# A change to a kernel

A Trainium2 kernel in raw Bass. Each change is traced through the code before it is run; then its result is given, and at the end why.

## The inputs

From the reference program:

~~~python
kernel_name = 'mk_seq_preln_d1_jaxref_r8_2ebc8a'
_drawn_inputs = setup_inputs
def setup_inputs(seed: int=0):
    np.random.seed(seed)
    _w = jnp.asarray
    def _L0_attn_setup():
        import jax, jax.numpy as jnp
        import numpy as np
        HIDDEN = 256
        N_HEADS = 16
        HEAD_DIM = HIDDEN // N_HEADS
        def rotate_half(x):
            x1, x2 = jnp.split(x, 2, axis=-1)
            return jnp.concatenate([-x2, x1], axis=-1)
        key = jax.random.key(seed)
        k0, k1, k2, k3, k4 = jax.random.split(key, 5)
        B, S = (1, 256)
        scale = 1.0 / np.sqrt(HIDDEN)
        return {'hidden_states': jax.random.normal(k0, (B, S, HIDDEN), dtype=jnp.float32), 'Wq': jax.random.normal(k1, (HIDDEN, HIDDEN), dtype=jnp.float32) * scale, 'Wk': jax.random.normal(k2, (HIDDEN, HIDDEN), dtype=jnp.float32) * scale, 'Wv': jax.random.normal(k3, (HIDDEN, HIDDEN), dtype=jnp.float32) * scale, 'Wo': jax.random.normal(k4, (HIDDEN, HIDDEN), dtype=jnp.float32) * scale, 'gate': jnp.zeros((1, N_HEADS, 1, 1), dtype=jnp.float32)}
    _L0_attn_in = _L0_attn_setup()
    def _L0_ffn_setup():
        import jax, jax.numpy as jnp
        import numpy as np
        B, S, D, H = (4, 256, 256, 1024)
        def fwht(x):
            orig_shape = x.shape
            n = orig_shape[-1]
            x = x.reshape(-1, n)
            h = 1
            while h < n:
                xb = x.reshape(-1, n // (2 * h), 2, h)
                a = xb[:, :, 0, :]
                b = xb[:, :, 1, :]
                x = jnp.stack([a + b, a - b], axis=2).reshape(-1, n)
                h *= 2
            scale = jnp.asarray(1.0 / np.sqrt(n), dtype=x.dtype)
            return (x * scale).reshape(orig_shape)
        key = jax.random.key(seed)
        kx, k1, k2, k3 = jax.random.split(key, 4)
        x = jax.random.normal(kx, (B, S, D), dtype=jnp.float32)
        W1 = jax.random.normal(k1, (H, D), dtype=jnp.float32) * (1.0 / np.sqrt(D))
        W2 = jax.random.normal(k2, (D, H), dtype=jnp.float32) * (1.0 / np.sqrt(H))
        W3 = jax.random.normal(k3, (H, D), dtype=jnp.float32) * (1.0 / np.sqrt(D))
        return {'x': x, 'W1': W1, 'W2': W2, 'W3': W3}
    _L0_ffn_in = _L0_ffn_setup()
    _d = {'L0_attn_hidden_states': _L0_attn_in['hidden_states'], 'L0_attn_Wq': _L0_attn_in['Wq'], 'L0_attn_Wk': _L0_attn_in['Wk'], 'L0_attn_Wv': _L0_attn_in['Wv'], 'L0_attn_Wo': _L0_attn_in['Wo'], 'L0_attn_gate': _L0_attn_in['gate'], 'L0_ffn_W1': _L0_ffn_in['W1'], 'L0_ffn_W2': _L0_ffn_in['W2'], 'L0_ffn_W3': _L0_ffn_in['W3']}
    _x0 = _d['L0_attn_hidden_states']
    _d['L0_attn_hidden_states'] = jax.random.normal(jax.random.fold_in(jax.random.key(seed), 1), (4, 256, 256), dtype=_x0.dtype)
    del _x0
    return _d
def setup_inputs(seed=0):
    import zlib
    import numpy as np
    out = dict(_drawn_inputs(seed))
    spreads = {'L0_attn_gate': (0.0, 2.0)}
    factors = {}
    for name, (base, spread) in spreads.items():
        noise = np.random.default_rng([zlib.crc32(name.encode()), seed]).standard_normal(out[name].shape)
        drawn = base * np.exp(spread * noise) if base else spread * noise
        out[name] = jnp.asarray(drawn.astype(out[name].dtype))
    for name, factor in factors.items():
        out[name] = (out[name] * factor).astype(out[name].dtype)
    return out
~~~

## The kernel

This version passes the check below. Parts that the changes do not touch are left out, as marked.

~~~python
from contextlib import ExitStack
import numpy as np
import concourse.bass as bass
from concourse import mybir
F32 = mybir.dt.float32
F32R = mybir.dt.float32r
ALU = mybir.AluOpType
ACT = mybir.ActivationFunctionType
AX = mybir.AxisListType
P = 128
NB, S, D = 4, 256, 256
NH, HD = 16, 16
FF = 1024
TT = S // P
DC = D // P
FC = FF // P
NG = NH // 4
HH = NH // DC
STRIP = 32
VW = HD + 1
MAXROW = 64
EPS = 1e-5
SCALE = HD ** -0.5
C_ID, C_HAD, C_COS, C_SIN, C_MASK = 0, P, 2 * P, 2 * P + S, 2 * P + 2 * S
NCONST = C_MASK + HH
# ... lines 26 to 40 left out
def build(nc, x, wqT, wkT, wvT, woT, gate, w1T, w3T, w2T, const, out):
    with ExitStack() as ctx:
        def sb(name, shape, dt=F32):
            return ctx.enter_context(nc.sbuf_tensor(name, shape, dt))
        def sem(name):
            return ctx.enter_context(nc.semaphore(name))
        def bank(name):
            return ctx.enter_context(nc.psum_tensor(name, [P, 2, 256], F32))
# ... lines 49 to 110 left out
        parts = nc.dram_tensor("parts", [NB, 2, DC, 2, P, S], F32, kind="Internal").ap()
# ... lines 112 to 133 left out
        ROUNDS = range(-1, NB + 1)
        def chunk(b, c):
            return FC * b + c if 0 <= b < NB else None
        def chunk_bank(n):
            return (exp_bank if n % FC in (7, 0, 1, 2) else score_bank)[n % 2]
        def has(b):
            return 0 <= b < NB
        PIECES = (slice(0, 2), slice(2, 3), slice(3, 4))
        NP = len(PIECES)
        LN_ORDER = []
# ... lines 144 to 149 left out
        LN = {key: n for n, key in enumerate(LN_ORDER)}
        def xn_read(n):
            which, b = LN_ORDER[n]
            return (hT_ps if which == 1 else h2T_ps), b + 1
        @block.sync
        def _(sp):
            def xv(ap, b):
                return ap[b].rearrange("(t p) d -> p t d", p=P)
# ... lines 158 to 172 left out
            def write_parts(b, c):
                for half, (t, ready) in enumerate(((part_hi, part_hi_s), (part_lo, part_lo_s))):
                    sp.wait_ge(ready, DC * b + c + 1)
                    sp.dma_start(parts[b, half, c].rearrange("m p n -> p m n"), t[:, c].bitcast(F32)).then_inc(parts_out[c], 16)
            def load_stacks(b, c):
                sp.wait_ge(parts_out[c], 32 * (b + 1))
                if b == 0:
                    sp.wait_ge(stack_zero, 2)
                else:
                    sp.wait_ge(exp_ps, NH * (b - 1) + HH * (c + 1))
                for m, stack, slots in ((0, q_stack, (0, 1, 0)), (1, k_stack, (0, 0, 1))):
                    for s, half in enumerate(slots):
                        sp.dma_start(stack[HD * s:HD * s + HD, HH * c:HH * c + HH, :].bitcast(F32),
                                     parts[b, half, c, m].rearrange("(h d) n -> d h n", d=HD)).then_inc(stack_in[c], 16)
            def load_max(b):
                sp.wait_ge(nm_lo_s, b + 1)
                sp.dma_start(q_stack[MAXROW + 1:MAXROW + 2, :, :].rearrange("o h (t n) -> o (h t) n", t=TT).bitcast(F32),
                             nmT_lo[:].bitcast(F32)).then_inc(maxrow_in, 16)
            def store(b):
                sp.wait_ge(y_s, b + 1)
                sp.dma_start(xv(out, b), xs[:, b]).then_inc(y_out, 16)
# ... lines 194 to 209 left out
        def _(act):
# ... lines 211 to 218 left out
            def evac_hT(b):
                act.wait_ge(hT_ps, b + 1)
                if b >= 1:
                    act.wait_ge(v_ps, b)
                act.activation(hT_hi[:], misc_bank[0][:], ACT.Copy).then_inc(hT_hi_s, 1)
            def split_parts(b, c):
                act.wait_ge(rope_sum, DC * b + c + 1)
                if b >= 1:
                    act.wait_ge(parts_out[c], 32 * b)
                act.activation(part_hi[:, c], roped[:, c], ACT.Copy).then_inc(part_hi_s, 1)
            def evac_v(b):
                act.wait_ge(v_ps, b + 1)
                if b < 2:
                    act.wait_ge(v_const, 4)
                else:
                    act.wait_ge(pv_group, NG * (b - 1))
                act.activation(v_strips[b % 2][:, :, :, 0:HD],
                               misc_bank[0][:].rearrange("p t (h e) -> p t h e", e=HD), ACT.Copy).then_inc(v_sb, 1)
            def exp_elu(b):
                act.wait_ge(neg_s, b + 1)
                act.activation(elu, elu, ACT.Exp).then_inc(elu_s, 1)
            def evac_kfT(b):
                act.wait_ge(kfT_ps, b + 1)
                if b >= 1:
                    act.wait_ge(mem_ps, b)
                act.activation(kfT[:], misc_bank[0][:], ACT.Copy).then_inc(kfT_sb, 1)
            def evac_lin(b, u):
                act.wait_ge(lin_ps, 2 * b + u + 1)
                if b == 0:
                    act.wait_ge(w1_lo_s, 1)
                else:
                    act.wait_ge(comb_s, NP * b)
                act.activation(lin[:, 2 * u:2 * u + 2, :], misc_bank[u][:], ACT.Copy).then_inc(lin_sb, 1)
            def split_max(b):
                act.wait_ge(maxT_ps, b + 1)
                if b >= 1:
                    act.wait_ge(maxrow_in, 32 * b)
                act.activation(nmT_hi[:], pv_bank[0:TT * NH, 0, 0:P], ACT.Copy, scale=-1.0).then_inc(nm_hi_s, 1)
                act.wait_ge(nm_hi_s, b + 1)
                act.dma_start(q_stack[MAXROW:MAXROW + 1, :, :].rearrange("o h (t n) -> o (h t) n", t=TT).bitcast(F32),
                              nmT_hi[:].bitcast(F32)).then_inc(maxrow_in, 16)
            def exp_head(b, h):
                act.wait_ge(exp_ps, NH * b + h + 1)
                if NH * b + h >= 8:
                    act.wait_ge(pv_group, (NH * b + h - 8) // 4 + 1)
                act.activation(prob[:, h % 8], exp_bank[h % 2][:], ACT.Exp, scale=SCALE).then_inc(prob_s, 1)
            def evac_att(b, u):
                gs = PIECES[u]
                act.wait_ge(pv_group, NG * b + gs.stop)
                if b >= 1:
                    act.wait_ge(wo_ps, b)
                src = (pv_bank[:], pv_bank[:, 0:1], misc_bank[1][:, 0:1])[u]
                act.activation(att[:, gs, :], src, ACT.Copy).then_inc(att_sb, 1)
            def evac_h2T(b):
                act.wait_ge(h2T_ps, b + 1)
                if b >= 1:
                    act.wait_ge(up_ps, FC * b)
                act.activation(h2T_hi[:], pv_bank[:], ACT.Copy).then_inc(h2T_hi_s, 1)
            def ffn_tanh(n):
                act.wait_ge(up_ps, n + 1)
                if n == 0:
                    act.wait_ge(w1_lo_s, 1)
                if n >= 3:
                    act.wait_ge(hid_hi_s, n - 2)
                    act.wait_ge(hid_lo_s, n - 2)
                act.activation(ffn_work[n % 3], chunk_bank(n)[:, 0, :], ACT.Tanh, scale=0.5).then_inc(tanh_s, 1)
            def split_hid(n):
                act.wait_ge(hid_s, n + 1)
                if n >= 3:
                    act.wait_ge(down_ps, n - 2)
                act.activation(hid_hi[:, n % 3, :], ffn_work[n % 3], ACT.Copy).then_inc(hid_hi_s, 1)
            def ffn_step(n):
                if n is not None:
                    ffn_tanh(n)
                    if n % FC >= 1:
                        split_hid(n - 1)
            def split_wide(m):
                act.wait_ge(w13_in[m], 16)
                act.activation(w13_hi[:, m], wide_raw[:, m], ACT.Copy).then_inc(w13_hi_s, 1)
            def evac_hadamard(u):
                act.wait_ge(had_ps, u + 1)
                act.activation(w2_raw[:, 2 * u:2 * u + 2, :], exp_bank[u % 2][:], ACT.Copy, scale=1.0 / 64).then_inc(had_sb, 1)
            def split_w2():
                act.wait_ge(fly, 6)
                act.activation(w2_hi[:], w2_b, ACT.Copy).then_inc(w2_hi_s, 1)
            evac_hT(0)
            for m in range(2):
                split_wide(m)
            for r in ROUNDS:
                if has(r + 1):
                    split_parts(r + 1, 0)
                if has(r - 2):
                    ffn_tanh(chunk(r - 2, 7))
                if has(r + 1):
                    split_parts(r + 1, 1)
                if has(r - 2):
                    split_hid(chunk(r - 2, 7))
                if has(r - 1):
                    evac_h2T(r - 1)
                if has(r + 1):
                    evac_v(r + 1)
                if r < 0:
                    evac_hT(1)
                    evac_hadamard(0)
                    evac_hadamard(1)
                    exp_elu(0)
                    evac_hadamard(2)
                    evac_hadamard(3)
                    evac_kfT(0)
                    continue
                ffn_step(chunk(r - 1, 0))
                ffn_step(chunk(r - 1, 1))
                ffn_step(chunk(r - 1, 2))
                if has(r):
                    split_max(r)
                    evac_lin(r, 0)
                    evac_lin(r, 1)
                ffn_step(chunk(r - 1, 3))
                for h in range(NH):
                    if has(r):
                        exp_head(r, h)
                    if h in (2, 6, 12):
                        ffn_step(chunk(r - 1, {2: 4, 6: 5, 12: 6}[h]))
                    if h == 5 and has(r + 1):
                        exp_elu(r + 1)
                    if h == 8 and has(r + 2):
                        evac_hT(r + 2)
                    if h == 11 and has(r):
                        evac_att(r, 0)
                    if h == 14 and has(r - 1):
                        if r == NB:
                            ffn_tanh(chunk(r - 1, 7))
                        split_hid(chunk(r - 1, 6))
                if has(r):
                    evac_att(r, 1)
                if has(r + 1):
                    evac_kfT(r + 1)
                if has(r):
                    evac_att(r, 2)
                if r == 0:
                    split_w2()
            split_hid(chunk(NB - 1, 7))
        @block.gpsimd
        def _(pool):
            pool.memset(mhalf[:], -0.5).then_inc(mhalf_set, 1)
            pool.memset(q_stack[:].bitcast(F32), 0.0).then_inc(stack_zero, 1)
            def ln_power(n):
                if n == 0:
                    pool.wait_ge(mhalf_set, 1)
                pool.wait_ge(ln_ve, n + 1)
                if n >= 1:
                    pool.wait_ge(ln_xn, TT * n)
                pool.tensor_tensor(rstd[:], var_eps[:], mhalf[:], ALU.pow).then_inc(ln_rstd, 1)
            def rope_sums(b, c):
                pool.wait_ge(feat_s, b)
                pool.wait_ge(part_hi_s, DC * b)
                pool.wait_ge(part_lo_s, DC * b)
                pool.wait_ge(rope_prod, 4 * b + 2 * c + 2)
                pool.tensor_tensor(roped[:, c], prod[:, 2 * c], prod[:, 2 * c + 1],
                                   (ALU.subtract, ALU.add)[c]).then_inc(rope_sum, 1)
            def low_parts(b):
                for c in range(DC):
                    pool.wait_ge(part_hi_s, DC * b + c + 1)
                    pool.wait_ge(parts_out[c], 32 * b)
                    pool.tensor_tensor(part_lo[:, c], roped[:, c], part_hi[:, c].bitcast(F32), ALU.subtract).then_inc(part_lo_s, 1)
            def negative_part(b):
                pool.wait_ge(rope_sum, DC * (b + 1))
                pool.tensor_scalar(elu, roped[:], 0.0, None, ALU.min).then_inc(neg_s, 1)
            def hid_low(n):
                if n is None:
                    return
                pool.wait_ge(hid_hi_s, n + 1)
                if n >= 3:
                    pool.wait_ge(down_ps, n - 2)
                pool.tensor_tensor(hid_lo[:, n % 3, :], ffn_work[n % 3], hid_hi[:, n % 3, :].bitcast(F32),
                                   ALU.subtract).then_inc(hid_lo_s, 1)
            def norm_linear(b):
                pool.wait_ge(rden_s, (NP + 1) * b + 1)
                v = lin.rearrange("p g n -> p (g n)")
                pool.tensor_tensor(v, v, rden, ALU.mult).then_inc(norm_lin, 1)
            ln_power(0)
            pool.memset(k_stack[:].bitcast(F32), 0.0).then_inc(k_zero, 1)
            pool.wait_ge(k_zero, 1)
            pool.memset(k_stack[MAXROW:MAXROW + 2].bitcast(F32), 1.0).then_inc(stack_zero, 1)
            pool.wait_ge(stack_zero, 2)
            ln_power(1)
            pool.memset(wo[:], 0.0).then_inc(wo_zero, 1)
            pool.wait_ge(w13_hi_s, 2)
            pool.tensor_tensor(w13_lo[:, 1], wide_raw[:, 1], w13_hi[:, 1].bitcast(F32), ALU.subtract).then_inc(w3_lo_s, 1)
            for r in range(0, NB + 1):
                if has(r + 1):
                    rope_sums(r + 1, 0)
                if has(r - 1):
                    ln_power(LN[(2, r - 1)])
                if has(r + 1):
                    rope_sums(r + 1, 1)
                hid_low(chunk(r - 2, 7))
                if has(r + 1):
                    low_parts(r + 1)
                    negative_part(r + 1)
                hid_low(chunk(r - 1, 0))
                hid_low(chunk(r - 1, 1))
                for c in range(2, FC if r == NB else FC - 1):
                    hid_low(chunk(r - 1, c))
                    if c == 3 and has(r + 2):
                        ln_power(LN[(1, r + 2)])
                    if c == 3 and has(r):
                        norm_linear(r)
                if r == 0:
                    pool.wait_ge(w2_hi_s, 1)
                    pool.tensor_tensor(w2_lo[:], w2_b, w2_hi[:].bitcast(F32), ALU.subtract).then_inc(w2_lo_s, 1)
        @block.vector
        def _(dve):
            def zeros_and_ones():
                for k in range(2):
                    dve.memset(v_strips[k][:], 0.0).then_inc(v_const, 1)
                dve.memset(mem[:], 0.0).then_inc(mem_zero, 1)
                dve.wait_ge(v_const, 2)
                for k in range(2):
                    dve.memset(v_strips[k][:, :, :, HD:VW], 1.0).then_inc(v_const, 1)
            def ln_statistics(n):
                which, b = LN_ORDER[n]
                if which == 1:
                    dve.wait_ge(x_in[b], 16)
                else:
                    dve.wait_ge(x2_s, b + 1)
                if n >= 1:
                    dve.wait_ge(ln_mv, TT * n)
                for tt in range(TT):
                    dve.bn_stats(stats[:, tt, :], xs[:, b, tt, :]).then_inc(ln_stats, 1)
                if n >= 1:
                    dve.wait_ge(ln_xn, TT * n)
                for tt in range(TT):
                    dve.wait_ge(ln_stats, TT * n + tt + 1)
                    dve.bn_aggr(mv[:, tt, :], stats[:, tt, :]).then_inc(ln_mv, 1)
                dve.wait_ge(ln_mv, TT * (n + 1))
                if n >= 1:
                    dve.wait_ge(ln_rstd, n)
                dve.tensor_scalar(var_eps[:], mv[:, :, 1], EPS, None, ALU.add).then_inc(ln_ve, 1)
            def ln_normalise(n):
                which, b = LN_ORDER[n]
                dve.wait_ge(ln_rstd, n + 1)
                if n >= 1:
                    dve.wait_ge(*xn_read(n - 1))
                for tt in range(TT):
                    dve.tensor_scalar(xn[:, tt, :], xs[:, b, tt, :], mv[:, tt, 0:1], rstd[:, tt:tt + 1],
                                      ALU.subtract, ALU.mult).then_inc(ln_xn, 1)
            def low_hT(b):
                dve.wait_ge(hT_hi_s, b + 1)
                dve.tensor_tensor(hT_lo[:], misc_bank[0][:], hT_hi[:].bitcast(F32), ALU.subtract).then_inc(hT_lo_s, 1)
            def low_h2T(b):
                dve.wait_ge(h2T_hi_s, b + 1)
                dve.tensor_tensor(h2T_lo[:], pv_bank[:], h2T_hi[:].bitcast(F32), ALU.subtract).then_inc(h2T_lo_s, 1)
            def row_maxima(b, heads):
                for h in heads:
                    n = NH * b + h
                    dve.wait_ge(score_ps, n + 1)
                    if h == 0 and b >= 1:
                        dve.wait_ge(maxT_ps, b)
                    dve.tensor_reduce(rowmax[:, h, :], score_bank[h % 2][:], AX.X, ALU.max).then_inc(rowmax_s, 1)
            def rope_product(b, k):
                if b == 0:
                    dve.wait_ge(const_in, 16)
                else:
                    dve.wait_ge(rope_sum, 2 * b)
                    dve.wait_ge(feat_s, b)
                dve.wait_ge(qk_ps, 2 * (b + 1))
                c, table = ((0, cos2), (1, sin2), (1, cos2), (0, sin2))[k]
                dve.tensor_tensor(prod[:, k], misc_bank[c][:], table, ALU.mult).then_inc(rope_prod, 1)
            def first_rope_sums():
                for c, op in enumerate((ALU.subtract, ALU.add)):
                    dve.wait_ge(rope_prod, 2 * c + 2)
                    dve.tensor_tensor(roped[:, c], prod[:, 2 * c], prod[:, 2 * c + 1], op).then_inc(rope_sum, 1)
            def first_low_parts():
                for c in range(DC):
                    dve.wait_ge(part_hi_s, c + 1)
                    dve.tensor_tensor(part_lo[:, c], roped[:, c], part_hi[:, c].bitcast(F32), ALU.subtract).then_inc(part_lo_s, 1)
            def first_negative_part():
                dve.wait_ge(rope_sum, DC)
                dve.tensor_scalar(elu, roped[:], 0.0, None, ALU.min).then_inc(neg_s, 1)
            def features(b):
                dve.wait_ge(elu_s, b + 1)
                if b >= 1:
                    dve.wait_ge(lin_ps, 2 * b)
                dve.scalar_tensor_tensor(out=feat[:].rearrange("p c m n -> p (c m n)"),
                                         in0=roped[:].rearrange("p c m n -> p (c m n)"), scalar=1.0,
                                         in1=elu.rearrange("p c m n -> p (c m n)"),
                                         op0=ALU.add, op1=ALU.max).then_inc(feat_s, 1)
            def memory_strips(b):
                dve.wait_ge(mem_ps, b + 1)
                if b == 0:
                    dve.wait_ge(mem_zero, 1)
                else:
                    dve.wait_ge(lin_ps, 2 * b)
                for c in range(DC):
                    dve.tensor_tensor(mem[:, c, :, 0:VW],
                                      misc_bank[0][:, c, 0:HH * VW].rearrange("p (h e) -> p h e", e=VW),
                                      mask, ALU.mult).then_inc(mem_sb, 1)
            def weights(b, use):
                n = (NP + 1) * b + use
                groups = slice(0, NG) if use == 0 else PIECES[use - 1]
                cols = slice(groups.start * S, groups.stop * S)
                blocks = den_cols[:, cols].rearrange("p (k n) -> p k n", n=STRIP)
                if use == 0:
                    dve.wait_ge(lin_sb, 2 * (b + 1))
                    src = lin
                    if b == 0:
                        dve.wait_ge(gate_s, 3)
                        dve.wait_ge(fly, 6)
                        dve.wait_ge(had_ps, 4)
                    else:
                        dve.wait_ge(ginv_s, n)
                        dve.wait_ge(norm_att, NP * b)
                else:
                    dve.wait_ge(att_sb, NP * b + use)
                    src = att[:, groups, :]
                    dve.wait_ge(inv_s, n)
                dve.transpose(den_cols[:, cols], src.rearrange("p g n -> p (g n)")).then_inc(dencol_s, 1)
                dve.wait_ge(dencol_s, n + 1)
                if n >= 1:
                    dve.wait_ge(ginv_s, n)
                dve.reciprocal(inv[:, groups].rearrange("p g k -> p (g k)"), blocks[:, :, HD]).then_inc(inv_s, 1)
                dve.wait_ge(inv_s, n + 1)
                if n >= 1:
                    dve.wait_ge(rden_s, n)
                gw = gate2[:, 1 if use == 0 else 0, groups]
                width = [P, groups.stop - groups.start, S // STRIP]
                dve.tensor_tensor(ginv[:, groups], inv[:, groups], gw.unsqueeze(2).broadcast_to(width), ALU.mult).then_inc(ginv_s, 1)
                dve.wait_ge(ginv_s, n + 1)
                if use > 0:
                    dve.wait_ge(norm_lin, b + 1)
                full = [P, width[1] * width[2], STRIP]
                dve.transpose(rden[:, cols].rearrange("p (k n) -> p k n", n=STRIP),
                              ginv[:, groups].rearrange("p g k -> p (g k)").unsqueeze(2).broadcast_to(full)).then_inc(rden_s, 1)
            def combine(b, u):
                weights(b, u + 1)
                dve.wait_ge(rden_s, (NP + 1) * b + u + 2)
                gs = PIECES[u]
                piece = att[:, gs, :].rearrange("p g n -> p (g n)")
                dve.tensor_tensor(piece, piece, rden[:, gs.start * S:gs.stop * S], ALU.mult).then_inc(norm_att, 1)
                dve.wait_ge(norm_att, NP * b + u + 1)
                dve.wait_ge(norm_lin, b + 1)
                dve.tensor_tensor(piece, piece, lin[:, gs, :].rearrange("p g n -> p (g n)"), ALU.add).then_inc(comb_s, 1)
            def first_residual(b):
                dve.wait_ge(wo_ps, b + 1)
                dve.tensor_tensor(xs[:, b], xs[:, b], pv_bank[:], ALU.add).then_inc(x2_s, 1)
            def low_max(b):
                dve.wait_ge(nm_hi_s, b + 1)
                if b >= 1:
                    dve.wait_ge(maxrow_in, 32 * b)
                dve.scalar_tensor_tensor(out=nmT_lo[:], in0=pv_bank[0:TT * NH, 0, 0:P], scalar=-1.0,
                                         in1=nmT_hi[:].bitcast(F32), op0=ALU.mult, op1=ALU.subtract).then_inc(nm_lo_s, 1)
            def ffn_gate(n):
                if n is None:
                    return
                work = ffn_work[n % 3]
                dve.wait_ge(tanh_s, n + 1)
                dve.scalar_tensor_tensor(out=work, in0=work, scalar=1.0, in1=chunk_bank(n)[:, 0, :],
                                         op0=ALU.add, op1=ALU.mult).then_inc(gated_s, 1)
                dve.wait_ge(gated_s, n + 1)
                dve.tensor_tensor(work, work, chunk_bank(n)[:, 1, :], ALU.mult).then_inc(hid_s, 1)
            def second_residual(b):
                dve.wait_ge(down_ps, FC * (b + 1))
                dve.wait_ge(ln_xn, TT * (LN[(2, b)] + 1))
                dve.tensor_tensor(xs[:, b], xs[:, b], down_bank[:], ALU.add).then_inc(y_s, 1)
            def gate_weights():
                dve.wait_ge(gate_exp, 1)
                dve.tensor_scalar(gsum[:], gexp[:], 1.0, None, ALU.add).then_inc(gate_s, 1)
                dve.wait_ge(gate_s, 1)
                dve.reciprocal(gate2[:, 1], gsum[:]).then_inc(gate_s, 1)
                dve.wait_ge(gate_s, 2)
                dve.tensor_scalar(gate2[:, 0], gate2[:, 1], -1.0, 1.0, ALU.mult, ALU.add).then_inc(gate_s, 1)
            def butterfly(s):
                if s == 0:
                    dve.wait_ge(had_sb, 4)
                    dve.wait_ge(w3_lo_s, 1)
                else:
                    dve.wait_ge(fly, 2 * s)
                src, dst = ((w2_raw, w2_b), (w2_b, w2_raw), (w2_raw, w2_b))[s]
                i, o = (v.rearrange("p (o k i) n -> p o k (i n)", k=2, i=4 >> s) for v in (src, dst))
                for k, op in enumerate((ALU.add, ALU.subtract)):
                    dve.tensor_tensor(o[:, :, k], i[:, :, 0], i[:, :, 1], op).then_inc(fly, 1)
            zeros_and_ones()
            ln_statistics(0)
            ln_normalise(0)
            for m in range(3):
                dve.wait_ge(wqkv_hi_s, m + 1)
                dve.tensor_tensor(wqkv_lo[:, m], wqkv_raw[:, m], wqkv_hi[:, m].bitcast(F32), ALU.subtract).then_inc(wqkv_lo_s, 1)
                if m == 0:
                    low_hT(0)
            ln_statistics(1)
            for k in range(4):
                rope_product(0, k)
            first_rope_sums()
            ln_normalise(1)
            first_low_parts()
            first_negative_part()
            low_hT(1)
            dve.wait_ge(w13_hi_s, 1)
            dve.tensor_tensor(w13_lo[:, 0], wide_raw[:, 0], w13_hi[:, 0].bitcast(F32), ALU.subtract).then_inc(w1_lo_s, 1)
            gate_weights()
            features(0)
            butterfly(0)
            memory_strips(0)
            for r in range(0, NB + 1):
                for h in range(NH):
                    if has(r):
                        row_maxima(r, (h,))
                    if h == 13 and has(r - 2):
                        second_residual(r - 2)
                    if h == 1 and has(r - 1):
                        combine(r - 1, 2)
                    if 3 <= h < 7 and has(r + 1):
                        rope_product(r + 1, h - 3)
                    if h == 4 and has(r - 1):
                        first_residual(r - 1)
                        ln_statistics(LN[(2, r - 1)])
                    if h == 7:
                        ffn_gate(chunk(r - 2, 7))
                    if h == 5 and has(r - 1):
                        ln_normalise(LN[(2, r - 1)])
                    if h == 9 and has(r - 1):
                        low_h2T(r - 1)
                    if h in (12, 14):
                        ffn_gate(chunk(r - 1, h // 2 - 6))
                ffn_gate(chunk(r - 1, 2))
                if has(r):
                    low_max(r)
                    if r == 0:
                        butterfly(1)
                        butterfly(2)
                ffn_gate(chunk(r - 1, 3))
                if has(r):
                    weights(r, 0)
                if has(r + 2):
                    ln_statistics(LN[(1, r + 2)])
                ffn_gate(chunk(r - 1, 4))
                if has(r + 2):
                    ln_normalise(LN[(1, r + 2)])
                if has(r + 1):
                    features(r + 1)
                ffn_gate(chunk(r - 1, 5))
                if has(r + 2):
                    low_hT(r + 2)
                if has(r):
                    combine(r, 0)
                ffn_gate(chunk(r - 1, 6))
                if has(r):
                    combine(r, 1)
                if has(r + 1):
                    memory_strips(r + 1)
            ffn_gate(chunk(NB - 1, 7))
            second_residual(NB - 1)
        @block.tensor
        def _(pe):
            free = {}
            def claim(bank):
                if bank.name in free:
                    pe.wait_ge(*free[bank.name])
                return bank
            def three(out_ap, lhs, rhs, start, stop, **kw):
                pe.matmul(out_ap, lhs[0], rhs[0], start=start, stop=False, **kw)
                pe.matmul(out_ap, lhs[0], rhs[1], start=False, stop=False, **kw)
                return pe.matmul(out_ap, lhs[1], rhs[0], start=False, stop=stop, **kw)
            def transpose_rows(n):
                which, b = LN_ORDER[n]
                done, reader = ((hT_ps, hT_lo_s), (h2T_ps, h2T_lo_s))[which - 1]
                if n == 0:
                    pe.wait_ge(const_in, 16)
                pe.wait_ge(ln_xn, TT * (n + 1))
                bank = claim(misc_bank[0] if which == 1 else pv_bank)
                for c in range(DC):
                    for tt in range(TT):
                        mm = pe.transpose(bank[:, c, tt * P:tt * P + P], xn[:, tt, c * P:c * P + P], ident)
                mm.then_inc(done, 1)
                free[bank.name] = (reader, b + 1)
            def project_qk(b, part):
                if part == 0:
                    pe.wait_ge(hT_hi_s, b + 1)
                    pe.wait_ge(hT_lo_s, b + 1)
                if part < 2 and b == 0:
                    pe.wait_ge(wqkv_hi_s, part + 1)
                    pe.wait_ge(wqkv_lo_s, part + 1)
                c, m = divmod(part, 2)
                bank = claim(misc_bank[c]) if m == 0 else misc_bank[c]
                cols = slice(c * P, c * P + P)
                for k in range(DC):
                    mm = three(bank[:, m, :], (wqkv_hi[:, m, k, cols], wqkv_lo[:, m, k, cols]),
                               (hT_hi[:, k, :], hT_lo[:, k, :]), k == 0, k == DC - 1)
                if m == 1:
                    mm.then_inc(qk_ps, 1)
                free[bank.name] = (rope_prod, 4 * (b + 1))
            def project_v(b, tt):
                if b == 0:
                    pe.wait_ge(wqkv_hi_s, 3)
                    pe.wait_ge(wqkv_lo_s, 3)
                bank = claim(misc_bank[0]) if tt == 0 else misc_bank[0]
                rows = slice(tt * P, tt * P + P)
                for k in range(DC):
                    mm = three(bank[:, tt, :], (hT_hi[:, k, rows], hT_lo[:, k, rows]),
                               (wqkv_hi[:, 2, k, :], wqkv_lo[:, 2, k, :]), k == 0, k == DC - 1)
                if tt == TT - 1:
                    mm.then_inc(v_ps, 1)
                free[bank.name] = (v_sb, b + 1)
            def scores(b, heads):
                for h in heads:
                    if h % HH == 0:
                        pe.wait_ge(stack_in[h // HH], 96 * (b + 1))
                    bank = claim(score_bank[h % 2])
                    for tt in range(TT):
                        mm = pe.matmul(bank[:, tt, :], q_stack[0:MAXROW, h, tt * P:tt * P + P], k_stack[0:MAXROW, h, :],
                                       start=True, stop=True)
                    mm.then_inc(score_ps, 1)
                    free[bank.name] = (rowmax_s, NH * b + h + 1)
            def transpose_max(b):
                pe.wait_ge(rowmax_s, NH * (b + 1))
                bank = claim(pv_bank)
                pe.transpose(bank[0:TT * NH, 0, 0:P], rowmax[:].rearrange("p h t -> p (h t)"), ident).then_inc(maxT_ps, 1)
                free[bank.name] = (nm_lo_s, b + 1)
            def shifted_scores(b, h):
                if h == 0:
                    pe.wait_ge(maxrow_in, 32 * (b + 1))
                bank = claim(exp_bank[h % 2])
                for tt in range(TT):
                    mm = pe.matmul(bank[:, tt, :], k_stack[:, h, tt * P:tt * P + P], q_stack[:, h, :],
                                   start=True, stop=True)
                mm.then_inc(exp_ps, 1)
                free[bank.name] = (prob_s, NH * b + h + 1)
            def product_v(b, g, tt):
                if g == 0 and tt == 0:
                    pe.wait_ge(v_sb, b + 1)
                bank, half = (pv_bank, g % 2) if g < 3 else (misc_bank[1], 0)
                if tt == 0:
                    pe.wait_ge(prob_s, NH * b + 4 * g + 4)
                    if g != 1:
                        claim(bank)
                for j in range(4):
                    h = 4 * g + j
                    mm = pe.matmul(bank[STRIP * j:STRIP * j + STRIP, half, :], v_strips[b % 2][:, tt, h, :],
                                   prob[:, h % 8, tt, :], start=(tt == 0), stop=(tt == TT - 1))
                if tt == TT - 1:
                    mm.then_inc(pv_group, 1)
                free[bank.name] = (att_sb, NP * b + (1, 1, 2, 3)[g])
            def transpose_features(b):
                pe.wait_ge(feat_s, b + 1)
                bank = claim(misc_bank[0])
                for tt in range(TT):
                    for c in range(DC):
                        mm = pe.transpose(bank[:, tt, c * P:c * P + P], feat[:, c, 1, tt * P:tt * P + P], ident)
                mm.then_inc(kfT_ps, 1)
                free[bank.name] = (kfT_sb, b + 1)
            def memory(b):
                pe.wait_ge(kfT_sb, b + 1)
                pe.wait_ge(v_sb, b + 1)
                bank = claim(misc_bank[0])
                for c in range(DC):
                    for tt in range(TT):
                        mm = pe.matmul(bank[:, c, 0:HH * VW], kfT[:, tt, c * P:c * P + P],
                                       v_strips[b % 2][:, tt, HH * c:HH * c + HH, 0:VW],
                                       start=(tt == 0), stop=(tt == TT - 1))
                mm.then_inc(mem_ps, 1)
                free[bank.name] = (mem_sb, 2 * (b + 1))
            def read_memory(b, c):
                pe.wait_ge(mem_sb, 2 * (b + 1))
                bank = claim(misc_bank[c])
                for u in range(2):
                    mm = pe.matmul(bank[:, u, :], mem[:, c, 4 * u:4 * u + 4, :].rearrange("p h e -> p (h e)"),
                                   feat[:, c, 0, :], start=True, stop=True)
                mm.then_inc(lin_ps, 1)
                free[bank.name] = (lin_sb, 2 * b + c + 1)
            def project_out(b, g):
                if g == 0 and b == 0:
                    pe.wait_ge(wo_in, 64)
                pe.wait_ge(comb_s, NP * b + (1, 1, 2, 3)[g])
                bank = claim(pv_bank) if g == 0 else pv_bank
                for tt in range(TT):
                    mm = pe.matmul(bank[:, tt, :], att[:, g, tt * P:tt * P + P], wo[:, g, :],
                                   start=(g == 0 and tt == 0), stop=(g == NG - 1), skip_group_check=True)
                if g == NG - 1:
                    mm.then_inc(wo_ps, 1)
                free[bank.name] = (x2_s, b + 1)
            def ffn_up(n, m):
                if n is None:
                    return
                b, c = divmod(n, FC)
                if m == 0 and c == 0:
                    if b == 0:
                        pe.wait_ge(w13_hi_s, 2)
                        pe.wait_ge(w1_lo_s, 1)
                        pe.wait_ge(w3_lo_s, 1)
                    pe.wait_ge(h2T_hi_s, b + 1)
                    pe.wait_ge(h2T_lo_s, b + 1)
                bank = claim(chunk_bank(n)) if m == 0 else chunk_bank(n)
                cols = slice(c * P, c * P + P)
                for k in range(DC):
                    mm = three(bank[:, m, :], (w13_hi[:, m, k, cols], w13_lo[:, m, k, cols]),
                               (h2T_hi[:, k, :], h2T_lo[:, k, :]), k == 0, k == DC - 1)
                if m == 1:
                    mm.then_inc(up_ps, 1)
                free[bank.name] = (hid_s, n + 1)
            def ffn_down(n):
                if n is None:
                    return
                b, c = divmod(n, FC)
                if n == 0:
                    pe.wait_ge(w2_hi_s, 1)
                    pe.wait_ge(w2_lo_s, 1)
                pe.wait_ge(hid_hi_s, n + 1)
                pe.wait_ge(hid_lo_s, n + 1)
                bank = claim(down_bank) if c == 0 else down_bank
                for tt in range(TT):
                    rows = slice(tt * P, tt * P + P)
                    mm = three(bank[:, tt, :], (hid_hi[:, n % 3, rows], hid_lo[:, n % 3, rows]),
                               (w2_hi[:, c, :], w2_lo[:, c, :]), c == 0 and tt == 0, c == FC - 1,
                               skip_group_check=True)
                mm.then_inc(down_ps, 1)
                free[bank.name] = (y_s, b + 1)
            def hadamard(u):
                if u == 0:
                    pe.wait_ge(w2_in, 16)
                bank = claim(exp_bank[u % 2])
                for k in range(2):
                    mm = pe.matmul(bank[:, k, :], had, w2_raw[:, 2 * u + k, :], start=True, stop=True)
                mm.then_inc(had_ps, 1)
                free[bank.name] = (had_sb, u + 1)
            UP_AT = ((),) * 10 + ((0,), (1,), (2,), (3,), (4,), (5,))
            UP_IN_EXP = {0: (4, 0), 1: (4, 1), 3: (5, 0), 4: (5, 1), 8: (6, 0), 11: (6, 1)}
            DOWN_IN_EXP = {2: 2, 7: 3, 12: 4}
            transpose_rows(0)
            for part in range(4):
                project_qk(0, part)
            for tt in range(TT):
                project_v(0, tt)
            transpose_rows(1)
            for u in range(4):
                hadamard(u)
            transpose_features(0)
            memory(0)
            for r in range(0, NB + 1):
                for h in range(NH):
                    if has(r):
                        scores(r, (h,))
                    if h < 4 and has(r + 1):
                        project_qk(r + 1, h)
                    if 1 <= h < 5 and has(r - 1):
                        project_out(r - 1, h - 1)
                    if h in (9, 10) and has(r + 1):
                        project_v(r + 1, h - 9)
                    if h == 8 and has(r - 1):
                        transpose_rows(LN[(2, r - 1)])
                    if h in (5, 6):
                        ffn_up(chunk(r - 2, 7), h - 5)
                    if h == 11:
                        ffn_down(chunk(r - 2, 7))
                    for i in UP_AT[h]:
                        ffn_up(chunk(r - 1, i // 2), i % 2)
                if has(r):
                    transpose_max(r)
                    read_memory(r, 0)
                ffn_down(chunk(r - 1, 0))
                if has(r):
                    read_memory(r, 1)
                for m in range(2):
                    ffn_up(chunk(r - 1, 3), m)
                ffn_down(chunk(r - 1, 1))
                for h in range(NH):
                    if has(r):
                        shifted_scores(r, h)
                    if h in UP_IN_EXP:
                        c, m = UP_IN_EXP[h]
                        ffn_up(chunk(r - 1, c), m)
                    if has(r) and h >= 5 and h % 4 in (1, 2):
                        product_v(r, h // 4 - 1, h % 4 - 1)
                    if h == 7 and has(r + 2):
                        transpose_rows(LN[(1, r + 2)])
                    if h in DOWN_IN_EXP:
                        ffn_down(chunk(r - 1, DOWN_IN_EXP[h]))
                if r == NB:
                    for m in range(2):
                        ffn_up(chunk(r - 1, 7), m)
                if has(r + 1):
                    transpose_features(r + 1)
                ffn_down(chunk(r - 1, 5))
                if has(r):
                    for tt in range(TT):
                        product_v(r, NG - 1, tt)
                if has(r + 1):
                    memory(r + 1)
                ffn_down(chunk(r - 1, 6))
            ffn_down(chunk(NB - 1, 7))
def kernel(L0_attn_hidden_states, L0_attn_Wq, L0_attn_Wk, L0_attn_Wv, L0_attn_Wo, L0_attn_gate,
           L0_ffn_W1, L0_ffn_W2, L0_ffn_W3):
    import concourse.bacc as bacc
    from concourse.bass_utils import run_bass_kernel_spmd
    def turned(w):
        return np.ascontiguousarray(np.asarray(w).T)
    gates = np.ascontiguousarray(np.repeat(np.asarray(L0_attn_gate).reshape(NG, 4).T, STRIP, axis=0))
    arrays = {
        "x": np.ascontiguousarray(L0_attn_hidden_states),
        "wqT": turned(L0_attn_Wq), "wkT": turned(L0_attn_Wk), "wvT": turned(L0_attn_Wv), "woT": turned(L0_attn_Wo),
        "gate": gates,
        "w1T": turned(L0_ffn_W1), "w3T": turned(L0_ffn_W3), "w2T": turned(L0_ffn_W2),
        "const": shape_constants(),
    }
    nc = bacc.Bacc("TRN2", target_bir_lowering=False, num_devices=1)
    aps = [nc.dram_tensor(f"in_{n}", a.shape, F32, kind="ExternalInput").ap() for n, a in arrays.items()]
    out = nc.dram_tensor("out_y", (NB, S, D), F32, kind="ExternalOutput").ap()
    build(nc, *aps, out)
    r = run_bass_kernel_spmd(nc, [{f"in_{n}": a for n, a in arrays.items()}], core_ids=[0])
    return r.results[0]["out_y"]
~~~

## The check

Each version is built for the chip and then run in the instruction-level simulator with its race detector on. The run must end, and the outputs must be finite and agree with the reference within bounds. A version can fail by a data race, a semaphore race, a deadlock, NaN or inf, wrong values, a read of memory that it has not written, or a refusal by the build. The simulator fills memory that was never written with NaN and refuses most reads of bytes that still belong to an earlier tile.

## Change 1, to the kernel above

~~~diff
--- before.py
+++ after.py
@@ -620,12 +620,11 @@
             features(0)
             butterfly(0)
             memory_strips(0)
+            row_maxima(0, (0, 1))
             for r in range(0, NB + 1):
                 for h in range(NH):
-                    if has(r):
+                    if has(r) and h >= 2:
                         row_maxima(r, (h,))
-                    if h == 13 and has(r - 2):
-                        second_residual(r - 2)
                     if h == 1 and has(r - 1):
                         combine(r - 1, 2)
                     if 3 <= h < 7 and has(r + 1):
@@ -639,22 +638,26 @@
                         ln_normalise(LN[(2, r - 1)])
                     if h == 9 and has(r - 1):
                         low_h2T(r - 1)
-                    if h in (12, 14):
-                        ffn_gate(chunk(r - 1, h // 2 - 6))
-                ffn_gate(chunk(r - 1, 2))
+                    if h == 13:
+                        ffn_gate(chunk(r - 1, 0))
                 if has(r):
                     low_max(r)
-                    if r == 0:
-                        butterfly(1)
-                        butterfly(2)
+                ffn_gate(chunk(r - 1, 1))
+                ffn_gate(chunk(r - 1, 2))
+                if has(r - 2):
+                    second_residual(r - 2)
+                if has(r + 2):
+                    ln_statistics(LN[(1, r + 2)])
                 ffn_gate(chunk(r - 1, 3))
+                if r == 0:
+                    butterfly(1)
+                if has(r + 2):
+                    ln_normalise(LN[(1, r + 2)])
+                if r == 0:
+                    butterfly(2)
                 if has(r):
                     weights(r, 0)
-                if has(r + 2):
-                    ln_statistics(LN[(1, r + 2)])
                 ffn_gate(chunk(r - 1, 4))
-                if has(r + 2):
-                    ln_normalise(LN[(1, r + 2)])
                 if has(r + 1):
                     features(r + 1)
                 ffn_gate(chunk(r - 1, 5))
@@ -666,6 +669,7 @@
                 if has(r):
                     combine(r, 1)
                 if has(r + 1):
+                    row_maxima(r + 1, (0, 1))
                     memory_strips(r + 1)
             ffn_gate(chunk(NB - 1, 7))
             second_residual(NB - 1)
@@ -854,9 +858,10 @@
                 hadamard(u)
             transpose_features(0)
             memory(0)
+            scores(0, (0, 1))
             for r in range(0, NB + 1):
                 for h in range(NH):
-                    if has(r):
+                    if has(r) and h >= 2:
                         scores(r, (h,))
                     if h < 4 and has(r + 1):
                         project_qk(r + 1, h)
@@ -875,11 +880,10 @@
                 if has(r):
                     transpose_max(r)
                     read_memory(r, 0)
-                ffn_down(chunk(r - 1, 0))
-                if has(r):
                     read_memory(r, 1)
                 for m in range(2):
                     ffn_up(chunk(r - 1, 3), m)
+                ffn_down(chunk(r - 1, 0))
                 ffn_down(chunk(r - 1, 1))
                 for h in range(NH):
                     if has(r):
@@ -899,6 +903,8 @@
                 if has(r + 1):
                     transpose_features(r + 1)
                 ffn_down(chunk(r - 1, 5))
+                if has(r + 1):
+                    scores(r + 1, (0, 1))
                 if has(r):
                     for tt in range(TT):
                         product_v(r, NG - 1, tt)
~~~

### Trace

1. Diff by hunk.
   - DVE: `row_maxima(0, (0, 1))` after `memory_strips(0)`. Touches `rowmax`, `score_bank[0/1]`, `rowmax_s`.
   - DVE loop: `row_maxima` only for h >= 2; `second_residual(r - 2)` leaves h == 13.
   - DVE: chunk 0's gate goes from h == 12 to h == 13. Chunk 1's gate goes from h == 14 to after `low_max(r)`. `second_residual`, `ln_statistics` and `ln_normalise` of (1, r+2), and `butterfly(1)`, `butterfly(2)` are re-placed. Touches `hid_s`, `nm_lo_s`, `y_s`, `ln_*`, `fly`.
   - DVE round end: `row_maxima(r + 1, (0, 1))` before `memory_strips(r + 1)`.
   - PE: `scores(0, (0, 1))` before the loop; in-loop scores only for h >= 2.
   - PE: `ffn_down(chunk(r - 1, 0))` goes behind `read_memory(r, 1)` and `ffn_up` of chunk 3.
   - PE: `scores(r + 1, (0, 1))` after `ffn_down` of chunk 5.
   - No ACT, Pool or SP line changes.

2. Early scores, first trip. `scores(0, (0, 1))` waits `stack_in[0]` >= 96. `load_stacks(0, 0)` supplies that through `parts_out[0]` >= 32 and `stack_zero` >= 2. Neither depends on DVE's `row_maxima(0, ...)`. On DVE, `memory_strips(0)` waits `mem_ps` >= 1, and PE issues `memory(0)` before `scores(0, ...)`. DVE then gets `score_ps` 1 and 2. The first trip proceeds.

3. Early scores, end of round 0. Does `scores(1, 0)` overwrite a bank still being read? `claim(score_bank[0])` waits on `rowmax_s` >= 15 (head 14 of batch 0), because chunks of batch -1 are None. The stack waits 96*2 = 192. `load_stacks(1, 0)` needs `exp_ps` >= 0 + 8, and all sixteen heads were issued earlier on PE. So `q_stack` heads 0 to 7 are rewritten only after `shifted_scores(0, 0..7)` completed. For `rowmax`, h == 0 waits `maxT_ps` >= 1, and `transpose_max(0)` completed before that increment. The order holds.

4. Early scores, middle trip r = 2, taken on its own. `score_bank[0]` was last used by chunk 6 of batch 1 (n = 14), so the claim is `hid_s` >= 15. DVE's `ffn_gate(14)` follows `combine(2, 0)`, which needs `att_sb` from groups 0 and 1. PE issued those at h = 5, 6, 9, 10. `tanh` for n = 14 is at ACT h == 12. None of these needs PE to pass `scores(3, ...)`. The claim can be met.

5. Moved LN and butterflies at r = 0. `ln_statistics` of (1, 2) now precedes `weights(0, 0)`. `ln_normalise` waits `ln_rstd`; Pool runs `ln_power(LN[(1, r + 2)])` at c == 3 before `norm_linear(r)`, which is what waits for `rden_s`. So Pool does not need `weights` first. `butterfly(1)` still waits `fly` >= 2 and `butterfly(2)` waits `fly` >= 4. `weights(0, 0)` keeps `dve.wait_ge(fly, 6)`, and both butterflies stand ahead of it. The SP issue order is left out, so its interaction with the later `store` is not judged.

6. The gates moved behind `low_max`. Question: does ACT need chunk 1's `hid_s` before it can give `low_max` its input? DVE in round r now runs: h == 13 `ffn_gate(chunk(r - 1, 0))`; then `low_max(r)`, starting `dve.wait_ge(nm_hi_s, b + 1)`; only then `ffn_gate(chunk(r - 1, 1))`, which ends `.then_inc(hid_s, 1)`.

   ACT in round r runs `ffn_step(chunk(r - 1, 0))`, `ffn_step(chunk(r - 1, 1))`, `ffn_step(chunk(r - 1, 2))`, and then `split_max(r)`, whose activation does `.then_inc(nm_hi_s, 1)`. Inside `ffn_step(n)`: `ffn_tanh(n)` and, `if n % FC >= 1`, `split_hid(n - 1)`, which begins `act.wait_ge(hid_s, n + 1)` for its own argument.

7. Numbers for r = 0: `chunk(-1, c)` is None, `ffn_step(None)` does nothing, ACT reaches `split_max(0)` and `nm_hi_s` becomes 1. Round 0 gets through.

8. Numbers for r = 1: chunks are n = 0, 1, 2 of batch 0.
   - ACT: `ffn_step(0)` does tanh of chunk 0 (0 % 8 = 0, no split). `ffn_step(1)` does tanh of chunk 1, then `split_hid(0)`, waiting `hid_s` >= 1. `ffn_step(2)` does tanh of chunk 2, then `split_hid(1)`, waiting `hid_s` >= 2. `split_max(1)` comes after it.
   - DVE: at h == 13, `ffn_gate(0)` brings `hid_s` to 1. Next, `low_max(1)` waits `nm_hi_s` >= 2, which stands at 1.
   - ACT stands at `hid_s` >= 2 with `hid_s` at 1. The only increment of `hid_s` is in `ffn_gate`, and the next `ffn_gate(1)` lies behind `low_max(1)` on DVE. The only increment of `nm_hi_s` is in `split_max`, behind `split_hid(1)` on ACT.
   
   The Trainium skill states that the ScalarE and VectorE queues are strict FIFO, so neither engine can pass its blocked wait. In the earlier order, chunk 1's gate at h == 14 preceded `low_max`, and that removed order is what let `split_hid(1)` through.

9. Could PE or Pool break this cycle? Pool's `hid_low(1)` waits `hid_hi_s` >= 2, which comes from the blocked `split_hid(1)`. PE passes `transpose_max(1)` once `rowmax_s` reaches 32. Its moved `ffn_down(0)` needs only `hid_hi_s` and `hid_lo_s` of chunk 0. No increment of `hid_s` or `nm_hi_s` stands on PE, Pool or in the printed SP code. Nothing releases the pair.

10. Remaining place: PE's `ffn_down(0)` now follows `ffn_up` of chunk 3. Chunk 3 claims `score_bank[1]`, freed by `rowmax_s` of head 15, and `ffn_down(0)` increments `down_ps` before `ffn_down(1)` as before. `split_hid(n)` for n = 3 waits `down_ps` >= 1, after `split_max` on ACT, so this move closes no second cycle. `second_residual(r - 2)` first acts at r = 2, past the point of step 8.

11. Weighing. The cycle at r = 1 between ACT's `split_hid(1)` and DVE's `low_max(1)` is independent of timing: it arises on every schedule. The memory accesses added before it (steps 2, 3 and 5) are ordered by waits in the printed lines. The forecast is a deadlock in round 1, with DVE waiting on `nm_hi_s` and ACT waiting on `hid_s`.

Verdict before the run: it deadlocks (chance of passing: 2 in 100).

### Result

The version deadlocked.

~~~text
DeadlockException: Deadlock detected!
simulate(): machine quiescent with 8 timeline(s) still parked — deadlock:
  Core 0: ACT waits for DVE, DVE waits for ACT.
  Core 0: ACT is stuck at I-320 (Activation, kernel.py:289): hid_s (Sem184) is 1 and must be >= 2. DVE I-1261 (TensorTensor, kernel.py:579) would add 1, but comes 3 instructions after I-1256, where DVE is stuck; 30 more instructions would add to it.
  Core 0: DVE is stuck at I-1256 (EventSemaphore, just before kernel.py:569): nm_hi_s (Sem165) is 1 and must be >= 2. ACT I-323 (Activation, kernel.py:256) would add 1, but comes 2 instructions after I-320, where ACT is stuck; 2 more instructions would add to it.
  Core 0: PE is stuck at I-2246 (EventSemaphore, just before kernel.py:684): hid_hi_s (Sem185) is 1 and must be >= 2. ACT I-320 (Activation, kernel.py:289) would add 1, but ACT is stuck at it; 30 more instructions would add to it.
  Core 0: SP is stuck at I-127 (DMACopy, kernel.py:189): nm_lo_s (Sem166) is 1 and must be >= 2. DVE I-1257 (TensorScalarPtr, kernel.py:569) would add 1, but comes 1 instruction after I-1256, where DVE is stuck; 2 more instructions would add to it.
  Core 0: PL is stuck at I-827 (TensorTensor, kernel.py:393): hid_hi_s (Sem185) is 1 and must be >= 2. ACT I-320 (Activation, kernel.py:289) would add 1, but ACT is stuck at it; 30 more instructions would add to it.
~~~

## Trying a fix

Step 8 found this fault. ACT's `split_hid(1)` wants `hid_s` at 2 and finds 1, while DVE's `low_max(1)` wants `nm_hi_s` at 2 and finds 1. The repair must put chunk 1's gate ahead of `low_max(r)`; chunk 2's gate may stay behind it.

~~~diff
--- before.py
+++ after.py
@@ -641,7 +641,7 @@
                     if h == 13:
                         ffn_gate(chunk(r - 1, 0))
+                ffn_gate(chunk(r - 1, 1))
                 if has(r):
                     low_max(r)
-                ffn_gate(chunk(r - 1, 1))
                 ffn_gate(chunk(r - 1, 2))
                 if has(r - 2):
~~~

Chunk 1's gate needs `tanh_s` from before `split_hid(1)`, so ACT passes it and reaches `split_max(r)` before `ffn_step` of chunk 3 asks for chunk 2's `hid_s`. The remaining risk lies in what the deadlock hid: the later `second_residual`, which frees `down_bank`, the early scores of rounds 1 to 3, and the left-out SP order. The printed waits show no second cycle, so a pass is likely. Chance of passing: 88 in 100.

The patched version passed the check.

The run confirms that the deadlock is gone and that no second fault shows in the simulator; the patched version was not run on a chip. The patch cures the cycle and gives up one move of the change: `low_max(r)` again stands behind chunk 1's gate.

"The repair must put chunk 1's gate ahead" is false: issuing `split_max(r)` before `ffn_step(chunk(r - 1, 2))` on ACT would break the same cycle.

The deadlock did not hide batch 1's early scores, since PE had passed them.

## Why change 1 failed

Two in-order streams deadlock when each holds, behind its own blocked wait, the increment that the other needs. The rule comes from the code and the message, with the Trainium skill's strict FIFO for ScalarE and VectorE queues. Before the change, chunk 1's gate at h == 14 stood ahead of `low_max`.

The skill lists unsatisfiable semaphore waits as a cause of hangs, so a chip would be harmed too: it would hang (not run).

The trace in hindsight. The forecast of a deadlock in round 1 was right, and step 8 decided it.

Step 9 is false where it says the moved `ffn_down(0)` "needs only `hid_hi_s` and `hid_lo_s` of chunk 0": for n == 0 it also waits `w2_hi_s` >= 1 and `w2_lo_s` >= 1. The finding stands, since the message shows PE parked later, at the wait of `ffn_down(1)`.

Steps 2, 3 and 5 rest on the order of SP calls that is left out; only step 5 says so. The pass of the patched version settles, for the simulator, the early scores, the moved LN work and the moved `ffn_down(0)`, all of which it keeps.

To carry over. When a change moves work behind a wait on one engine, find the instruction that satisfies that wait and list every wait ahead of it on its own engine. Put in real counts, starting with the first round where both exist. If one of those waits cannot be met without the moved work, directly or through another engine, the engines deadlock.
